# A change to a kernel

A Trainium2 kernel in raw Bass. Each change is traced through the code before it is run; then its result is given, and at the end why.

## The inputs

The reference program's inputs, by name, type and shape:

~~~text
L0_attn_x: float32 [4, 1024, 128]
L0_attn_ln_gamma: float32 [128]
L0_attn_ln_beta: float32 [128]
L0_attn_w_qkv: float32 [128, 3072]
L0_attn_w_out: float32 [1024, 128]
L0_attn_b_out: float32 [128]
L0_ffn_w_gate: float32 [352, 128]
L0_ffn_w_up: float32 [352, 128]
L0_ffn_w_down: float32 [128, 352]
~~~

## The kernel

This version passes the check below. Parts that the changes do not touch are left out, as marked.

~~~python
import itertools
from contextlib import ExitStack
import numpy as np
import concourse.bass as bass
from concourse import mybir
F32 = mybir.dt.float32
F32R = mybir.dt.float32r
I32 = mybir.dt.int32
ALU = mybir.AluOpType
ACT = mybir.ActivationFunctionType
AX = mybir.AxisListType
PART = 128
BATCH, TOKENS, D = 4, 1024, 128
HEADS, HD = 16, 64
INNER = HEADS * HD
FFN = 352
BLOCK = 16
EPS = 1e-5
SCALE = HD ** -0.5
TILES = BATCH * TOKENS // PART
TPB = TOKENS // PART
PPB = HEADS // 2
PAIRS = BATCH * PPB
JT = TOKENS // PART
CH = 512
RING = 8
STEPS = 2 * JT
HALF = TPB // 2
SETS = 3
FIRST_KEYS = 2
QUARTER = CH // 2
KSL = [(0, 128), (128, 128), (256, FFN - 256)]
GT = 4
GROUPS = TILES // GT
ROUND_C = 1.5 * 2.0 ** 22
TIES_DOWN = 1.0 - 2.0 ** -22
EXPONENT = 0x7F800000
RSQRT_SEED = 0x5F3759DF
# ... lines 39 to 41 left out
def each(scale, blocks):
    return scale[:, 0:blocks].unsqueeze(2).broadcast_to([PART, blocks, BLOCK])
def block_program(nc, ctx, x_d, gamma_d, beta_d, wqkv_d, wout_d, bout_d, wg_d, wu_d, wd_d,
                  cos_d, sin_d, ident_d, sums_d, recips_d, out_d):
    def sb(name, shape, dt=F32):
        return ctx.enter_context(nc.sbuf_tensor(name, shape, dt))
    def sem(name):
        return ctx.enter_context(nc.semaphore(name))
    resid = sb("resid", [PART, TILES, D])
# ... lines 51 to 57 left out
    bout = sb("bout", [PART, D])
    wqkv = sb("wqkv", [PART, 2, 3, PART])
    wout = sb("wout", [PART, D])
    kq = sb("kq", [PART, 4, TOKENS])
    raw, swp = [kq[:, 1], kq[:, 3]], [kq[:, 0], kq[:, 2]]
    sin_part = sb("sin_part", [PART, 2, TOKENS])
    heads = sb("heads", [PART, SETS, 2, 2, TOKENS], F32R)
    max_rows = sb("max_rows", [PART, TOKENS], F32R)
    one_rows = sb("one_rows", [PART, PART], F32R)
    mask = sb("mask", [PART, HALF])
    v = sb("v", [PART, 2, JT, PART])
    negmax = sb("negmax", [PART, 2, 2, HALF, 2])
    maxcol = sb("maxcol", [PART, 2, PART])
    probs = sb("probs", [PART, RING, 2, CH])
    first_sum = sb("first_sum", [PART, 2, 2, CH])
    psum_keys = sb("psum_keys", [PART, 2, 2, CH])
    sums = sb("sums_kept", [PART, 2, QUARTER])
    oT = sb("oT", [PART, 2, TOKENS])
# ... lines 76 to 82 stand in the diff
    qrecip = sb("qrecip", [PART, 96])
    qscale = sb("qscale", [PART, 96])
    wgT = sb("wgT", [PART, FFN])
    wuT = sb("wuT", [PART, FFN])
    wdT = sb("wdT", [PART, 3, D])
# ... lines 88 to 95 stand in the diff
    yT = xnT
    y_exp = xn[:, :, :].rearrange("p (g t) d -> p g (t d)", g=2)
    y_val = [xnT[:, g * CH:(g + 1) * CH] for g in range(GROUPS)]
    tanh_all, h_all = ([probs_flat[:, (2 * i + q) * GT * FFN:(2 * i + q + 1) * GT * FFN] for q in range(2)]
                    for i in range(2))
    hT = probs_flat[:, 4 * GT * FFN:4 * GT * FFN + GT * 3 * PART]
    h_exp = [t[:, :].rearrange("p c a n -> p (c a n)")[:, 0:GT * FFN] for t in (psum_keys, first_sum)]
    st = [ctx.enter_context(nc.psum_tensor(f"st{i}", [PART, 2, CH], F32)) for i in range(2)]
    mx = ctx.enter_context(nc.psum_tensor("mx", [PART, 2, CH], F32))
    ms = ctx.enter_context(nc.psum_tensor("ms", [PART, CH], F32))
    po = ctx.enter_context(nc.psum_tensor("po", [PART, CH], F32))
    halves = [st[0][:, c] for c in range(2)]
    gate_up, hT_banks = [mx, st[1]], [ms, po]
    ln_in, tables_in, bout_in = sem("ln_in"), sem("tables_in"), sem("bout_in")
    x_in, ffw_in = [sem(f"x{b}_in") for b in range(BATCH)], sem("ffw_in")
    step = sem("step")
    const_done, one_rows_done = sem("const_done"), sem("one_rows_done")
    bias_added = sem("bias_added")
    xn_done, xnT_ps, xnT_done = sem("xn_done"), sem("xnT_ps"), sem("xnT_done")
    wq_done, wT_ps, wT_done = sem("wq_done"), sem("wT_ps"), sem("wT_done")
    pair_in, wout_in = [sem("even_pair_in"), sem("odd_pair_in")], sem("wout_in")
    mx_full, mx_free, ms_full, ms_free = (sem(n) for n in ("mx_full", "mx_free", "ms_full", "ms_free"))
    po_copied = sem("po_copied")
    cos_done, swap_in = sem("cos_done"), [sem("swap_k_in"), sem("swap_q_in")]
    rotated, hi_done, lo_done = sem("rotated"), sem("hi_done"), sem("lo_done")
    mask_done, key_part = sem("mask_done"), sem("key_part")
    maxcol_done = sem("maxcol_done")
# ... lines 123 to 128 stand in the diff
    h_val_done, hq_done, hT_ps, hT_done = sem("h_val_done"), sem("hq_done"), sem("hT_ps"), sem("hT_done")
    down_ps, y_done, stored, pool_step = sem("down_ps"), sem("y_done"), sem("stored"), sem("pool_step")
    UNITS = (
        (("K", 0),), (("K", 1), ("S", 1)), (("K", 2), ("B", 1)), (("K", 3),),
        (("V", 0),), (("V", 1), ("S", 0)), (("O", 0), ("B", 0)), (("O", 1),))
    def target(P, kind, u):
        return P + {"K": 2, "V": 1, "O": -1, "B": int(u == 0), "S": -u}[kind]
# ... lines 136 to 138 left out
    FIRST, LAST_P = -2, PAIRS
    def batch_unit(P, d):
        if P % PPB == 5 and P < PAIRS - PPB and d in (3, 4):
            return [("X", P // PPB + 1, d - 3)]
        if P % PPB == 4 and PPB < P < PAIRS and d in (3, 4):
            return [("Y", 2 * (P // PPB - 1) + d - 3, 0)]
        return []
    def units_at(P, d):
        return [(kind, target(P, kind, u), u) for kind, u in UNITS[d]
                if 0 <= target(P, kind, u) < PAIRS] + batch_unit(P, d)
    order = [unit for P in range(FIRST, LAST_P + 1) for d in range(JT) for unit in units_at(P, d)]
    order += [("Y", GROUPS - 2, 0), ("Y", GROUPS - 1, 0)]
    order_of = {unit: n for n, unit in enumerate(order)}
    def filled(engine, unit):
        engine.wait_ge(ms_full, order_of[unit] + 1)
    def read_out(engine, unit):
# ... lines 155 to 160 stand in the diff
            if P in after:
                after[P]()
    def over_groups(group, after={}):
        for g in range(GROUPS):
            group(g, g % 2)
            if g in after:
                after[g]()
    def present(P):
        return 0 <= P < PAIRS
    block = ctx.enter_context(nc.Block())
    @block.sync
    def _(sp):
        def load_x(b):
            sp.dma_start(resid[:, b * TPB:(b + 1) * TPB, :], x_d[b].rearrange("(t p) d -> p t d", p=PART))\
              .then_inc(x_in[b], 16)
# ... lines 176 to 184 left out
        sp.dma_start(w_raw[:, 6 * D:6 * D + FFN], wd_d).then_inc(ffw_in, 16)
        def load_pair(X):
# ... lines 187 to 190 left out
            sp.dma_start(wqkv[:, X % 2, :, :],
                         wqkv_d.rearrange("d (s c) -> d s c", s=3)[:, :, w_at:w_at + PART])\
              .then_inc(pair_in[X % 2], 16)
# ... lines 194 to 209 left out
        def return_reciprocals(F, c):
# ... lines 211 to 215 left out
            for a in range(2):
                sp.dma_start(rsum[HD * a:HD * a + HD, bass.ts(c, CH)],
                             recips_d[c, a * CH:(a + 1) * CH].partition_broadcast(HD)).then_inc(recips_in, 16)
        def pair(P):
            F, L = P - 1, P + 2
# ... lines 221 to 242 left out
        for g in range(GROUPS):
            sp.wait_ge(y_done, g + 1)
            sp.dma_start(out_d[g * GT:(g + 1) * GT, :, :].rearrange("t p d -> p t d"),
                         resid[:, g * GT:(g + 1) * GT, :]).then_inc(stored, 16)
        sp.wait_ge(stored, 16 * GROUPS)
    @block.gpsimd
    def _(pool):
# ... lines 250 to 254 left out
        for a in range(2):
            nc.gpsimd.memset(one_rows[HD * a:HD * a + HALF, :].bitcast(F32), 1.0).then_inc(one_rows_done, 1)
        pool.wait_ge(one_rows_done, 2)
        def add_step(P, i):
# ... lines 259 to 261 left out
            wait(pool, exp_done, STEPS * P + i + 1)
            if jt == FIRST_KEYS + 1:
                if P > 0:
                    filled(pool, ("S", P - 1, c))
                first = probs[:, (STEPS * P + i - 1) % RING]
            else:
                pool.wait_ge(key_sum, keys_added(P, c) + jt - FIRST_KEYS - 1)
# ... lines 269 to 293 stand in the diff
            t = resid[:, b * TPB:(b + 1) * TPB, :]
            nc.gpsimd.tensor_tensor(t, t, bout[:, :].unsqueeze(1).broadcast_to([PART, TPB, D]), ALU.add)\
              .then_inc(bias_added, 1)
        def normalise(F, c):
            pool.wait_ge(recips_in, 32 * (2 * F + c) + 32)
            pool.wait_ge(po_copied, 2 * F + c + 1)
            t = oT[:, F % 2, bass.ts(c, CH)]
            nc.gpsimd.tensor_tensor(t, t, rsum[:, bass.ts(c, CH)], ALU.mult).then_inc(norm_done, 1)
        def rope_add(L, s):
            pool.wait_ge(cos_done, 4 * L + 2 * s + 2)
            pool.wait_ge(swap_in[s], 64 * L + 64)
            nc.gpsimd.tensor_tensor(raw[s], raw[s], swp[s], ALU.add).then_inc(rotated, 1)
        def rope_lo(L, s):
            pool.wait_ge(hi_done, 2 * L + s + 1)
            nc.gpsimd.tensor_tensor(heads[:, L % SETS, s, 1], raw[s], heads[:, L % SETS, s, 0].bitcast(F32), ALU.subtract)\
              .then_inc(lo_done, 1)
        def pair(P):
            F, N, L = P - 1, P + 1, P + 2
            b = (P + 3) // PPB
            for i in range(STEPS):
                if i == 0 and b < BATCH and P == max(PPB * b - 3, 0):
# ... lines 315 to 324 stand in the diff
                    rope_add(L, 0)
                if i == 9 and present(F):
                    normalise(F, 1)
                if i == 11 and present(L):
                    rope_add(L, 1)
                if i == 12 and present(L):
                    rope_lo(L, 0)
                if present(P):
                    add_step(P, i)
        round_weights()
        over_pairs(pair)
# ... lines 336 to 342 stand in the diff
        for c in range(2):
            act.wait_ge(xnT_ps, c + 1)
            nc.scalar.activation(xnT[:, bass.ts(c, CH)], halves[c], ACT.Identity, bias=beta[:, 0:1],
                                 scale=gamma[:, 0:1]).then_inc(xnT_done, 1)
        def ffn_weights():
            for m, wT in enumerate((wgT, wuT)):
                act.wait_ge(wT_ps, m + 1)
                nc.scalar.activation(wT[:, :], st[1][:, m, 0:FFN], ACT.Copy).then_inc(wT_done, 1)
            act.wait_ge(wT_ps, 3)
            nc.scalar.activation(wdT[:, 0:2, :].rearrange("p c d -> p (c d)"), halves[0][:, 0:2 * D], ACT.Copy)\
# ... lines 353 to 358 stand in the diff
                                 bias=beta[:, 0:1], scale=gamma[:, 0:1]).then_inc(ms_free, 1)
        def y_evac(g):
            filled(act, ("Y", g, 0))
            nc.scalar.activation(yT[:, g * CH:(g + 1) * CH], ms[:, :], ACT.Copy).then_inc(ms_free, 1)
        def exp(P, i):
            step_n = STEPS * P + i
            act.wait_ge(st_ps, step_n + 1)
# ... lines 366 to 372 left out
            nc.scalar.activation(probs[:, step_n % RING], st[step_n % 2][:, :], ACT.Exp, scale=SCALE)\
              .then_inc(exp_done, 1)
        def v_evac(N, u):
            filled(act, ("V", N, u))
# ... lines 377 to 383 left out
        def po_copy(F, c):
# ... lines 385 to 387 left out
            nc.scalar.activation(oT[:, F % 2, bass.ts(c, CH)], po[:, :], ACT.Copy).then_inc(po_copied, 1)
# ... lines 389 to 392 left out
        def pair(P):
            F, L = P - 1, P + 2
            for d in range(JT):
# ... lines 396 to 398 left out
                if d == 5 and present(L):
# ... lines 400 to 402 left out
                if d == 7 and present(L):
                    hi(L, 1)
                for kind, X, u in units_at(P, d):
                    if kind == "V":
                        v_evac(X, u)
                if d == 0 and present(F):
                    po_copy(F, 1)
                if d == 4 and present(P):
                    po_copy(P, 0)
                for kind, X, u in units_at(P, d):
                    if kind == "S":
                        sum_copy(X, u)
                    if kind == "X":
# ... lines 416 to 421 stand in the diff
                wait(act, gu_ps, GT * g + t + 1)
                nc.scalar.activation(tanh_all[q][:, t * FFN:(t + 1) * FFN], gate_up[t % 2][:, 0, 0:FFN], ACT.Tanh,
                                     scale=0.5).then_inc(tanh_done, 1)
        def copy_hT(g):
            kn = KSL[2][1]
            for t in range(GT):
                wait(act, hT_ps, GT * g + t + 1)
                at = t * 3 * PART
                nc.scalar.activation(hT[:, at:at + 2 * PART], hT_banks[t % 2][:, 0:2 * PART], ACT.Copy)
                nc.scalar.activation(hT[0:kn, at + 2 * PART:at + 3 * PART], hT_banks[t % 2][0:kn, 2 * PART:3 * PART],
                                     ACT.Copy).then_inc(hT_done, 1)
        def group(g, q):
            gate_tanh(g, q, (2, 3))
            if g < GROUPS - 1:
                gate_tanh(g + 1, 1 - q, (0, 1))
# ... lines 437 to 443 stand in the diff
        chain = [0]
        def link(ins):
            ins.then_inc(step, 1)
            chain[0] += 1
            dve.wait_ge(step, chain[0])
        def rsqrt(y, t, a):
            link(nc.vector.tensor_scalar(y.bitcast(I32), t.bitcast(I32), 1, None, ALU.logical_shift_right))
            link(nc.vector.tensor_scalar(y.bitcast(I32), y.bitcast(I32), -1.0, float(RSQRT_SEED),
                                         ALU.mult, ALU.add))
            for _ in range(3):
# ... lines 454 to 463 stand in the diff
            mean, var, tmp0, tmp1, tmp2, rstd = columns(b)
            me, se, mo, so = (ln_stats[:, b * TPB:(b + 1) * TPB, i] for i in (1, 2, 4, 5))
            dve.wait_ge(step, chain[0])
            link(nc.vector.tensor_tensor(mean, me, mo, ALU.add))
            link(nc.vector.tensor_scalar(mean, mean, 0.5, None, ALU.mult))
            link(nc.vector.tensor_tensor(tmp0, me, mo, ALU.subtract))
            link(nc.vector.scalar_tensor_tensor(tmp0, tmp0, 0.25, tmp0, ALU.mult, ALU.mult))
            link(nc.vector.tensor_tensor(var, se, so, ALU.add))
            link(nc.vector.scalar_tensor_tensor(var, var, 1.0 / D, tmp0, ALU.mult, ALU.add))
            link(nc.vector.tensor_scalar(tmp0, var, EPS, None, ALU.add))
        def first_root(b):
            mean, var, tmp0, tmp1, tmp2, rstd = columns(b)
            rsqrt(rstd, tmp0, tmp1)
        def second_root(b):
            mean, var, tmp0, tmp1, tmp2, rstd = columns(b)
            link(nc.vector.tensor_tensor(tmp1, rstd, rstd, ALU.mult))
            link(nc.vector.tensor_tensor(tmp0, tmp1, var, ALU.mult))
            link(nc.vector.tensor_scalar(tmp0, tmp0, EPS, None, ALU.add))
            rsqrt(tmp2, tmp0, tmp1)
            link(nc.vector.tensor_tensor(rstd, rstd, tmp2, ALU.mult))
        def blocked(y):
            return y.rearrange("p (b k) -> p b k", k=BLOCK)
        def block_scales(x, scale, blocks):
            am, sc, rs = (b[:, 0:blocks] for b in (amax, scale, qrecip))
            link(nc.vector.tensor_reduce(am, blocked(x), AX.X, ALU.max, apply_absolute_value=True))
            link(nc.vector.tensor_scalar(sc, am, 1.0 / 6.0, 1e-12, ALU.mult, ALU.max))
            link(nc.vector.reciprocal(rs, sc))
            link(nc.vector.tensor_scalar(rs, rs, TIES_DOWN, None, ALU.mult))
        def scaled(x, val, blocks):
            return nc.vector.tensor_tensor(blocked(val), blocked(x), each(qrecip, blocks), ALU.mult)
        def exponents(val, exp):
            return nc.vector.tensor_scalar(exp.bitcast(I32), val.bitcast(I32), EXPONENT, None, ALU.bitwise_and)
        def round_and_scale(val, exp, scale, blocks):
            link(nc.vector.tensor_tensor(val, val, exp, ALU.add))
            link(nc.vector.tensor_tensor(val, val, exp, ALU.subtract))
            return nc.vector.tensor_tensor(blocked(val), blocked(val), each(scale, blocks),
# ... lines 500 to 521 stand in the diff
        def quantise_weights():
            dve.wait_ge(ffw_in, 16 * 7)
            block_scales(w_raw[:, 0:W_COLS], qscale, W_COLS // BLOCK)
            link(scaled(w_raw[:, 0:W_COLS], w_quant[:, 0:W_COLS], W_COLS // BLOCK))
            link(exponents(w_quant[:, 0:W_COLS], w_work[:, 0:W_COLS]))
            rounding_constants(w_work[:, 0:W_COLS]).then_inc(w_val_done, 1)
        def row_maxima(N, u):
# ... lines 529 to 531 left out
            nc.vector.tensor_reduce(negmax[:, t // HALF, :, t % HALF, half], banks[:, :], AX.X, ALU.max, negate=True)\
              .then_inc(mx_free, 1)
        def max_columns(N, c):
            dve.wait_ge(mx_free, 16 * N + 8 * c + 8)
            nc.vector.tensor_reduce(maxcol[:, c].rearrange("p (a k) -> p a k", a=2)[:, :, 0:HALF], negmax[:, c], AX.X,
                                    ALU.min).then_inc(maxcol_done, 1)
        def spread_maxima(N, c):
# ... lines 539 to 542 left out
            nc.vector.tensor_tensor(max_rows[:, bass.ts(c, CH)].rearrange("p (t q) -> p t q", t=HALF),
                                    ms[:, 0:PART].unsqueeze(1).broadcast_to(tiles),
                                    mask[:, :].unsqueeze(2).broadcast_to(tiles), ALU.mult).then_inc(ms_free, 1)
        def first_keys(P, c, a):
# ... lines 547 to 549 left out
            nc.vector.tensor_reduce(first_sum[:, c, a], probs[:, 0:FIRST_KEYS, a].rearrange("p r n -> p n r"), AX.X,
                                    ALU.add).then_inc(key_part, 1)
        def rope_parts(L, u):
# ... lines 553 to 558 left out
            nc.vector.tensor_tensor(raw[s][:, part], ms[:, :], cos[:, part], ALU.mult).then_inc(cos_done, 1)
            nc.vector.tensor_tensor(sin_part[:, s, part], ms[:, :], sin[:, part], ALU.mult).then_inc(ms_free, 1)
        def reciprocals(F, c):
            dve.wait_ge(sums_in, 16 * (2 * F + c) + 16)
            nc.vector.reciprocal(spread[:, c, :], spread[:, c, :]).then_inc(recip_done, 1)
        def accumulate(F, u):
# ... lines 565 to 567 left out
            if F % PPB == 0:
                dve.wait_ge(bias_added, F // PPB + 1)
            first = (F // PPB) * TPB + HALF * u
            t = resid[:, first:first + HALF, :].rearrange("p t d -> p (t d)")
            nc.vector.tensor_tensor(t, ms[:, :], t, ALU.add).then_inc(ms_free, 1)
        def pair(P):
            F = P - 1
            for d in range(JT):
# ... lines 576 to 581 left out
                for kind, X, u in units_at(P, d):
                    if kind == "K":
                        rope_parts(X, u)
                    if kind == "B":
                        spread_maxima(X, u)
                    if kind == "O" and present(P):
                        accumulate(X, u)
                if present(P) and d in (1, 3, 5, 6):
                    first_keys(P, d // HALF, int(d in (3, 6)))
                if d == 3 and present(F) and present(P):
                    reciprocals(F, 1)
                if d == 7 and present(P):
                    reciprocals(P, 0)
                if present(P):
# ... lines 596 to 669 stand in the diff
        dve.wait_ge(key_sum, keys_added(PAIRS, 0))
        dve.wait_ge(pv_ps, STEPS * PAIRS)
        def gated(g, q):
            wait(dve, hT_ps, GT * (g - 1))
            for t in range(GT):
                e, h = tanh_all[q][:, t * FFN:(t + 1) * FFN], h_all[q][:, t * FFN:(t + 1) * FFN]
                gate, up = gate_up[t % 2][:, 0], gate_up[t % 2][:, 1]
                if t == 2 and g > 1:
                    add_residual(g - 2, q)
                wait(dve, tanh_done, GT * g + t + 1)
                link(nc.vector.scalar_tensor_tensor(h, e, 1.0, gate[:, 0:FFN], ALU.add, ALU.mult))
                nc.vector.scalar_tensor_tensor(h, h, 0.5, up[:, 0:FFN], ALU.mult, ALU.mult).then_inc(h_done, 1)
# ... lines 682 to 687 stand in the diff
            block_scales(h_all[q], h_scale[:, q], GT * FFN // BLOCK)
            link(scaled(h_all[q], h_all[q], GT * FFN // BLOCK))
            link(exponents(h_all[q], h_exp[q]))
            if g < GROUPS - 1:
                rounding_constants(h_exp[q]).then_inc(h_val_done, 1)
            else:
                link(rounding_constants(h_exp[q]))
                round_and_scale(h_all[q], h_exp[q], h_scale[:, q], GT * FFN // BLOCK).then_inc(h_own_done, 1)
        def add_residual(g, q):
            wait(dve, down_ps, g + 1)
# ... lines 698 to 705 stand in the diff
    def _(pe):
        mm = nc.tensor.matmul
        pe.wait_ge(ln_in, 48)
        pe.wait_ge(const_done, 1)
        pe.wait_ge(one_rows_done, 2)
        for c in range(2):
            pe.wait_ge(xn_done, HALF * c + HALF)
            for t in range(HALF):
                last = nc.tensor.transpose(halves[c][:, bass.ts(t, PART)], xn[:, HALF * c + t, :], ident[:, :])
            last.then_inc(xnT_ps, 1)
        def ffn_weights():
            pe.wait_ge(wq_done, 1)
            pe.wait_ge(xnT_done, 2)
            for m in range(2):
                for c, (k0, kn) in enumerate(KSL):
                    last = nc.tensor.transpose(st[1][:, m, k0:k0 + kn], w_quant[0:kn, (3 * m + c) * D:(3 * m + c + 1) * D],
                                               ident[0:kn, 0:kn])
                last.then_inc(wT_ps, 1)
            for c, (k0, kn) in enumerate(KSL):
                last = nc.tensor.transpose(halves[0][0:kn, c * D:(c + 1) * D], w_quant[:, 6 * D + k0:6 * D + k0 + kn],
                                           ident[:, :])
            last.then_inc(wT_ps, 1)
        def bank(unit):
            wait(pe, ms_free, order_of[unit])
        def scores(P, i):
# ... lines 731 to 742 left out
            for n, (stationary, moving) in enumerate(terms):
                for a in range(2):
                    rows = slice(HD * a, HD * a + HD)
                    last = mm(st[step_n % 2][:, a], stationary[rows], moving[rows], start=(n == 0), stop=(n == 3))
            last.then_inc(st_ps, 1)
        def times_v(step_n):
# ... lines 749 to 755 left out
            for a in range(2):
                last = mm(po[HD * a:HD * a + HD, :], v[:, P % 2, jt, HD * a:HD * a + HD],
                          probs[:, step_n % RING, a], start=(jt == 0), stop=(jt == JT - 1))
            last.then_inc(pv_ps, 1)
        def batch(X):
            return xnT[:, (X // PPB) * TOKENS:(X // PPB + 1) * TOKENS]
        def project_v(N, u):
            bank(("V", N, u))
            pe.wait_ge(pair_in[N % 2], 16 * (N // 2 + 1))
            for t in range(HALF):
                last = mm(ms[:, bass.ts(t, PART)], batch(N)[:, bass.ts(HALF * u + t, PART)], wqkv[:, N % 2, 2, :],
                          start=True, stop=True)
            last.then_inc(ms_full, 1)
# ... lines 769 to 778 left out
        def max_scores(N, u):
# ... lines 780 to 790 left out
            for a in range(2):
                rows = slice(HD * a, HD * a + HD)
                last = mm(banks[:, a, :], heads[rows, N % SETS, 1, 0, bass.ts(t, PART)],
                          heads[rows, N % SETS, 0, 0, bass.ts(half, CH)], start=True, stop=True)
            last.then_inc(mx_full, 1)
# ... lines 796 to 799 left out
        def softmax_sums(F, c):
# ... lines 801 to 803 left out
            for part in (first_sum, psum_keys):
                for j in range(4):
                    a, quarter = j // 2, bass.ts(j % 2, QUARTER)
                    last = mm(ms[32 * j:32 * j + 32, 0:QUARTER], ones[:, 0:32], part[:, c, a, quarter],
                              start=part is first_sum, stop=part is psum_keys)
            last.then_inc(ms_full, 1)
        def output_projection(F, u):
# ... lines 811 to 813 left out
            for t in range(HALF):
                last = mm(ms[:, bass.ts(t, D)], oT[:, F % 2, bass.ts(HALF * u + t, PART)], wout[:, :],
                          start=True, stop=True)
            last.then_inc(ms_full, 1)
# ... lines 818 to 847 left out
        def transpose_xn(b, c):
            bank(("X", b, c))
            pe.wait_ge(xn_done, TPB * b + HALF * c + HALF)
            for t in range(HALF):
                last = nc.tensor.transpose(ms[:, bass.ts(t, PART)], xn[:, HALF * c + t, :], ident[:, :])
            last.then_inc(ms_full, 1)
        def transpose_y(g):
            bank(("Y", g, 0))
            pe.wait_ge(yq_done, g + 1)
            for t in range(GT):
                last = nc.tensor.transpose(ms[:, bass.ts(t, PART)], y_val[g][:, bass.ts(t, D)], ident[:, :])
            last.then_inc(ms_full, 1)
        over_pairs(pair, {-2: ffn_weights})
        pe.wait_ge(mx_free, 16 * PAIRS)
        pe.wait_ge(po_copied, 2 * PAIRS)
        def gate_and_up(g, q, tiles):
            read_out(pe, ("Y", g, 0))
            for t in tiles:
                wait(pe, h_done, GT * g + t - 1)
                for half, wT in ((0, wgT), (1, wuT)):
                    last = mm(gate_up[t % 2][:, half, 0:FFN], yT[:, g * CH + t * PART:g * CH + (t + 1) * PART], wT[:, :],
                              start=True, stop=True)
                last.then_inc(gu_ps, 1)
        def transpose_h(g, q, t):
            wait(pe, hT_done, GT * g + t - 1)
            for c, (k0, kn) in enumerate(KSL):
                last = nc.tensor.transpose(hT_banks[t % 2][0:kn, c * PART:(c + 1) * PART],
                                           h_all[q][:, t * FFN + k0:t * FFN + k0 + kn], ident[:, :])
            last.then_inc(hT_ps, 1)
        def down(g, q):
            if g == GROUPS - 1:
                pe.wait_ge(h_own_done, 1)
            else:
                wait(pe, hq_done, g + 1)
            transpose_h(g, q, 0)
            transpose_h(g, q, 1)
            for t in range(GT):
                wait(pe, hT_done, GT * g + t + 1)
                for c, (k0, kn) in enumerate(KSL):
                    at = (3 * t + c) * PART
                    last = mm(halves[q][:, t * D:(t + 1) * D], hT[0:kn, at:at + PART], wdT[0:kn, c, :],
                              start=(c == 0), stop=(c == 2))
                if t + 2 < GT:
                    transpose_h(g, q, t + 2)
            last.then_inc(down_ps, 1)
        def group(g, q):
            gate_and_up(g, q, (2, 3))
            if g < GROUPS - 1:
                gate_and_up(g + 1, 1 - q, (0, 1))
            if g > 0:
                down(g - 1, 1 - q)
        def last_output():
            for u in range(2):
                output_projection(PAIRS - 1, u)
            read_out(pe, ("O", PAIRS - 1, 1))
        def last_y(g):
# ... lines 904 to 910 stand in the diff
def rope_tables():
    inv = (1.0 / np.float32(10000.0) ** (np.arange(0, HD, 2, dtype=np.float32) / np.float32(HD))).astype(np.float32)
    ang = np.arange(TOKENS, dtype=np.float32)[None, :] * inv[:, None]
    c, s = np.cos(ang).astype(np.float32), np.sin(ang).astype(np.float32)
    return np.concatenate([c, c, c, c]), np.concatenate([s, -s, s, -s])
def kernel(**inputs):
    import numpy as _np
# ... lines 918 to 937 left out
~~~

## The check

Each version is built for the chip and then run in the instruction-level simulator with its race detector on. The run must end, and the outputs must be finite and agree with the reference within bounds. A version can fail by a data race, a semaphore race, a deadlock, NaN or inf, wrong values, a read of memory that it has not written, or a refusal by the build. The simulator fills memory that was never written with NaN and refuses most reads of bytes that still belong to an earlier tile.

## Change 1, to the kernel above

~~~diff
--- before.py
+++ after.py
@@ -76,7 +76,8 @@
     rsum = sb("rsum", [PART, TOKENS])
     spread = sb("spread", [PART, 2, TOKENS // PART])
     xn = sb("xn", [PART, TPB, D])
-    ln_columns = sb("ln_columns", [PART, 12 * TILES])
+    ln_columns = sb("ln_columns", [PART, 13 * TILES])
+    y_recip = sb("y_recip", [PART, 2, CH // BLOCK])
     y_scale = sb("y_scale", [PART, 2, CH // BLOCK])
     h_scale = sb("h_scale", [PART, 2, GT * FFN // BLOCK])
     amax = sb("amax", [PART, 96])
@@ -88,8 +89,8 @@
     flat = "p a n -> p (a n)"
     probs_flat = probs[:, :].rearrange("p r a n -> p (r a n)")
     ln_stats = ln_columns[:, 0:6 * TILES].rearrange("p (t s) -> p t s", s=6)
-    ln_mean, ln_var, ln_tmp0, ln_tmp1, ln_tmp2, ln_rstd = (ln_columns[:, (6 + i) * TILES:(7 + i) * TILES]
-                                                           for i in range(6))
+    ln_mean, ln_var, ln_tmp0, ln_tmp1, ln_tmp2, ln_rstd, ln_shift = (
+        ln_columns[:, (6 + i) * TILES:(7 + i) * TILES] for i in range(7))
     W_COLS = 6 * D + FFN
     w_raw, w_quant = probs_flat[:, 0:2 * TOKENS], probs_flat[:, 2 * TOKENS:4 * TOKENS]
     w_work = psum_keys[:, :].rearrange("p c a n -> p (c a n)")
@@ -123,6 +124,9 @@
     st_ps, exp_done, pv_ps, key_sum = sem("st_ps"), sem("exp_done"), sem("pv_ps"), sem("key_sum")
     recip_done, norm_done = sem("recip_done"), sem("norm_done")
     sums_out, sums_in, recips_out, recips_in = (sem(n) for n in ("sums_out", "sums_in", "recips_out", "recips_in"))
+    stats_done, roots_begun, seeds_done, rstd_done = (sem(n) for n in ("stats_done", "roots_begun", "seeds_done",
+                                                                       "rstd_done"))
+    y_normalised, y_recip_done, y_scaled = sem("y_normalised"), sem("y_recip_done"), sem("y_scaled")
     w_val_done, y_val_done, yq_done = sem("w_val_done"), sem("y_val_done"), sem("yq_done")
     h_own_done = sem("h_own_done")
     gu_ps, tanh_done, h_done = sem("gu_ps"), sem("tanh_done"), sem("h_done")
@@ -155,6 +159,9 @@
         engine.wait_ge(ms_free, order_of[unit] + 1)
     def keys_added(P, c):
         return (JT - FIRST_KEYS - 1) * (2 * P + c)
+    ATTENTION_ROWS = slice(TPB, TILES)
+    def batch_rows(b):
+        return slice(b * TPB, (b + 1) * TPB)
     def over_pairs(pair, after={}):
         for P in range(FIRST, LAST_P + 1):
             pair(P)
@@ -269,25 +276,89 @@
                 first = psum_keys[:, c]
             nc.gpsimd.tensor_tensor(psum_keys[:, c], first, probs[:, (STEPS * P + i) % RING], ALU.add)\
               .then_inc(key_sum, 1)
-        def round_and_scale(val, exp, scale, blocks, step):
+        chain = [0]
+        def link(ins):
+            ins.then_inc(pool_step, 1)
+            chain[0] += 1
+            pool.wait_ge(pool_step, chain[0])
+        def round_and_scale(val, exp, scale, blocks):
             b3 = val.rearrange("p (b k) -> p b k", k=BLOCK)
-            nc.gpsimd.tensor_tensor(val, val, exp, ALU.add).then_inc(pool_step, 1)
-            pool.wait_ge(pool_step, step + 1)
-            nc.gpsimd.tensor_tensor(val, val, exp, ALU.subtract).then_inc(pool_step, 1)
-            pool.wait_ge(pool_step, step + 2)
+            link(nc.gpsimd.tensor_tensor(val, val, exp, ALU.add))
+            link(nc.gpsimd.tensor_tensor(val, val, exp, ALU.subtract))
             return nc.gpsimd.tensor_tensor(b3, b3, each(scale, blocks),
                                            ALU.mult)
-        rounds = itertools.count(0, 2)
         def round_weights():
             pool.wait_ge(w_val_done, 1)
-            round_and_scale(w_quant[:, 0:W_COLS], w_work[:, 0:W_COLS], qscale, W_COLS // BLOCK, next(rounds))\
-                .then_inc(wq_done, 1)
+            round_and_scale(w_quant[:, 0:W_COLS], w_work[:, 0:W_COLS], qscale, W_COLS // BLOCK).then_inc(wq_done, 1)
+        def scale_y(g):
+            pool.wait_ge(y_recip_done, g + 1)
+            y = y_val[g].rearrange("p (b k) -> p b k", k=BLOCK)
+            nc.gpsimd.tensor_tensor(y, y, each(y_recip[:, g % 2], CH // BLOCK), ALU.mult).then_inc(y_scaled, 1)
         def round_y(g):
             pool.wait_ge(y_val_done, g + 1)
-            round_and_scale(y_val[g], y_exp[:, g % 2], y_scale[:, g % 2], CH // BLOCK, next(rounds)).then_inc(yq_done, 1)
+            round_and_scale(y_val[g], y_exp[:, g % 2], y_scale[:, g % 2], CH // BLOCK).then_inc(yq_done, 1)
         def round_h(g, q):
             pool.wait_ge(h_val_done, g + 1)
-            round_and_scale(h_all[q], h_exp[q], h_scale[:, q], GT * FFN // BLOCK, next(rounds)).then_inc(hq_done, 1)
+            round_and_scale(h_all[q], h_exp[q], h_scale[:, q], GT * FFN // BLOCK).then_inc(hq_done, 1)
+        def variance(rows, statistics, root):
+            pool.wait_ge(stats_done, statistics)
+            mean, var, tmp0, tmp1 = (m[:, rows] for m in (ln_mean, ln_var, ln_tmp0, ln_tmp1))
+            me, se, mo, so = (ln_stats[:, rows, i] for i in (1, 2, 4, 5))
+            link(nc.gpsimd.tensor_tensor(mean, me, mo, ALU.add))
+            link(nc.gpsimd.tensor_scalar(mean, mean, 0.5, None, ALU.mult))
+            link(nc.gpsimd.tensor_tensor(tmp0, me, mo, ALU.subtract))
+            link(nc.gpsimd.tensor_tensor(tmp0, tmp0, tmp0, ALU.mult))
+            link(nc.gpsimd.tensor_scalar(tmp0, tmp0, 0.25, None, ALU.mult))
+            link(nc.gpsimd.tensor_tensor(var, se, so, ALU.add))
+            link(nc.gpsimd.tensor_scalar(var, var, 1.0 / D, None, ALU.mult))
+            link(nc.gpsimd.tensor_tensor(var, var, tmp0, ALU.add))
+            nc.gpsimd.tensor_scalar(tmp0, var, EPS, None, ALU.add).then_inc(roots_begun, 1)
+            pool.wait_ge(roots_begun, root)
+        def newton(y, rows, root):
+            t, a = ln_tmp0[:, rows], ln_tmp1[:, rows]
+            pool.wait_ge(seeds_done, root)
+            for _ in range(3):
+                link(nc.gpsimd.tensor_tensor(a, y, y, ALU.mult))
+                link(nc.gpsimd.tensor_tensor(a, a, t, ALU.mult))
+                link(nc.gpsimd.tensor_scalar(a, a, -0.5, 1.5, ALU.mult, ALU.add))
+                link(nc.gpsimd.tensor_tensor(y, y, a, ALU.mult))
+        def twice(rows, root):
+            tmp0, tmp1 = ln_tmp0[:, rows], ln_tmp1[:, rows]
+            newton(ln_rstd[:, rows], rows, root - 1)
+            link(nc.gpsimd.tensor_tensor(tmp1, ln_rstd[:, rows], ln_rstd[:, rows], ALU.mult))
+            link(nc.gpsimd.tensor_tensor(tmp0, tmp1, ln_var[:, rows], ALU.mult))
+            nc.gpsimd.tensor_scalar(tmp0, tmp0, EPS, None, ALU.add).then_inc(roots_begun, 1)
+            pool.wait_ge(roots_begun, root)
+        def shift(rows):
+            link(nc.gpsimd.tensor_tensor(ln_shift[:, rows], ln_mean[:, rows], ln_rstd[:, rows], ALU.mult))
+            nc.gpsimd.tensor_scalar(ln_shift[:, rows], ln_shift[:, rows], -1.0, None, ALU.mult).then_inc(rstd_done, 1)
+        def attention_norm(P, i):
+            rows = ATTENTION_ROWS
+            if (P, i) == (1, 6):
+                variance(rows, BATCH - 1, 1)
+            if (P, i) == (1, 14):
+                twice(rows, 2)
+            if (P, i) == (2, 14):
+                newton(ln_tmp2[:, rows], rows, 2)
+                link(nc.gpsimd.tensor_tensor(ln_rstd[:, rows], ln_rstd[:, rows], ln_tmp2[:, rows], ALU.mult))
+                shift(rows)
+        def ffn_norm(P, i):
+            b = P // PPB - 1
+            if b < 0:
+                return
+            if (P % PPB, i) == (1, 6):
+                variance(batch_rows(b), BATCH + b, b + 3)
+            if (P % PPB, i) == (1, 14):
+                newton(ln_rstd[:, batch_rows(b)], batch_rows(b), b + 3)
+                shift(batch_rows(b))
+            if (P % PPB, i) == (2, 12):
+                scale_y(2 * b)
+            if (P % PPB, i) == (3, 2):
+                scale_y(2 * b + 1)
+            if (P % PPB, i) == (3, 5):
+                round_y(2 * b)
+            if (P % PPB, i) == (3, 12):
+                round_y(2 * b + 1)
         def add_bias(b):
             pool.wait_ge(bout_in, 16)
             pool.wait_ge(xn_done, TPB * (b + 1))
@@ -315,10 +386,9 @@
                     add_bias(b)
                 if i == 1 and present(N):
                     rope_lo(N, 1)
-                if i == 8 and P % PPB == 3 and P > PPB:
-                    round_y(2 * (P // PPB) - 1)
-                if i == 14 and P % PPB == 2 and P > PPB:
-                    round_y(2 * (P // PPB) - 2)
+                if present(P):
+                    attention_norm(P, i)
+                    ffn_norm(P, i)
                 if i == 2 and present(F):
                     normalise(F, 0)
                 if i == 7 and present(L):
@@ -336,7 +406,18 @@
         def group(g, q):
             if g < GROUPS - 1:
                 round_h(g, q)
-        over_groups(group, {2: lambda: round_y(GROUPS - 2), 3: lambda: round_y(GROUPS - 1)})
+        def last_variance():
+            variance(batch_rows(BATCH - 1), 2 * BATCH - 1, BATCH + 2)
+        def last_roots():
+            newton(ln_rstd[:, batch_rows(BATCH - 1)], batch_rows(BATCH - 1), BATCH + 2)
+            shift(batch_rows(BATCH - 1))
+        def last_scaled():
+            scale_y(GROUPS - 2)
+            scale_y(GROUPS - 1)
+        def last_rounded():
+            round_y(GROUPS - 2)
+            round_y(GROUPS - 1)
+        over_groups(group, {0: last_variance, 1: last_roots, 2: last_scaled, 3: last_rounded})
     @block.scalar
     def _(act):
         act.wait_ge(ln_in, 48)
@@ -353,6 +434,25 @@
               .then_inc(wT_done, 1)
             kn = KSL[2][1]
             nc.scalar.activation(wdT[0:kn, 2, :], halves[0][0:kn, 2 * D:3 * D], ACT.Copy).then_inc(wT_done, 1)
+        def normalise_x(b, c):
+            act.wait_ge(rstd_done, 1)
+            if b > 1:
+                filled(act, ("X", b - 1, 1))
+                act.wait_ge(yq_done, 2 * b - 2)
+            else:
+                act.wait_ge(xnT_ps, 2)
+            for t in range(HALF * c, HALF * c + HALF):
+                j = b * TPB + t
+                nc.scalar.activation(xn[:, t, :], resid[:, j, :], ACT.Identity, bias=ln_shift[:, j:j + 1],
+                                     scale=ln_rstd[:, j:j + 1]).then_inc(xn_done, 1)
+        def normalise_y(g):
+            b = g // 2
+            act.wait_ge(rstd_done, b + 2)
+            filled(act, ("V", PPB * b + PPB - 1, 1))
+            for t in range(GT):
+                j = g * GT + t
+                nc.scalar.activation(y_val[g][:, t * D:(t + 1) * D], resid[:, j, :], ACT.Identity,
+                                     bias=ln_shift[:, j:j + 1], scale=ln_rstd[:, j:j + 1]).then_inc(y_normalised, 1)
         def x_evac(b, c):
             filled(act, ("X", b, c))
             nc.scalar.activation(xnT[:, b * TOKENS + c * CH:b * TOKENS + (c + 1) * CH], ms[:, :], ACT.Identity,
@@ -416,6 +516,10 @@
                         x_evac(X, u)
                     if kind == "Y":
                         y_evac(X)
+                if P % PPB == 4 and P < PAIRS - PPB and d in (0, 2):
+                    normalise_x(P // PPB + 1, d // 2)
+                if P % PPB == 2 and PPB < P < PAIRS and d in (0, 2):
+                    normalise_y(2 * (P // PPB - 1) + d // 2)
         over_pairs(pair)
         def gate_tanh(g, q, tiles):
             for t in tiles:
@@ -437,7 +541,10 @@
             if g > 0:
                 copy_hT(g - 1)
         gate_tanh(0, 0, (0, 1))
-        over_groups(group, {3: lambda: y_evac(GROUPS - 2), 4: lambda: y_evac(GROUPS - 1)})
+        def last_normalised():
+            normalise_y(GROUPS - 2)
+            normalise_y(GROUPS - 1)
+        over_groups(group, {2: last_normalised, 4: lambda: y_evac(GROUPS - 2), 5: lambda: y_evac(GROUPS - 1)})
         copy_hT(GROUPS - 1)
     @block.vector
     def _(dve):
@@ -454,10 +561,13 @@
                 link(nc.vector.scalar_tensor_tensor(a, y, -0.5, y, ALU.mult, ALU.mult))
                 link(nc.vector.tensor_tensor(a, a, t, ALU.mult))
                 link(nc.vector.scalar_tensor_tensor(y, a, 1.5, y, ALU.add, ALU.mult))
-        def tile_statistics(b):
+        def tile_statistics(b, done):
             for t in range(b * TPB, (b + 1) * TPB):
-                nc.vector.bn_stats(ln_stats[:, t, :], resid[:, t, :]).then_inc(step, 1)
-            chain[0] += TPB
+                last = nc.vector.bn_stats(ln_stats[:, t, :], resid[:, t, :])
+                if t % TPB < TPB - 1:
+                    last.then_inc(step, 1)
+            last.then_inc(done, 1)
+            chain[0] += TPB - 1
         def columns(b):
             return (m[:, b * TPB:(b + 1) * TPB] for m in (ln_mean, ln_var, ln_tmp0, ln_tmp1, ln_tmp2, ln_rstd))
         def variance(b):
@@ -500,22 +610,17 @@
                                            ALU.mult)
         def rounding_constants(exp):
             return nc.vector.tensor_scalar(exp, exp, 1.0, ROUND_C, ALU.max, ALU.mult)
-        def normalise_x(b):
-            if b > 1:
-                filled(dve, ("X", b - 1, 1))
-                dve.wait_ge(yq_done, 2 * b - 2)
-            elif b == 1:
-                dve.wait_ge(xnT_ps, 2)
+        def normalise_first():
             for t in range(TPB):
-                j = b * TPB + t
-                nc.vector.tensor_scalar(xn[:, t, :], resid[:, j, :], ln_mean[:, j:j + 1], ln_rstd[:, j:j + 1],
+                nc.vector.tensor_scalar(xn[:, t, :], resid[:, t, :], ln_mean[:, t:t + 1], ln_rstd[:, t:t + 1],
                                         ALU.subtract, ALU.mult).then_inc(xn_done, 1)
         dve.wait_ge(x_in[0], 16)
-        tile_statistics(0)
+        tile_statistics(0, step)
+        chain[0] += 1
         variance(0)
         first_root(0)
         second_root(0)
-        normalise_x(0)
+        normalise_first()
         dve.wait_ge(ln_in, 48)
         nc.vector.tensor_tensor(mask[:, :], ident[:, 0:HALF], ident[:, HD:HD + HALF], ALU.add).then_inc(mask_done, 1)
         dve.wait_ge(mask_done, 1)
@@ -596,74 +701,61 @@
                     next_batch(P, d)
                     finished_batch(P, d)
         def next_batch(P, d):
-            b = (P + 5) // PPB
-            if b >= BATCH:
-                return
-            if P % PPB == 3:
-                if d == 4:
-                    dve.wait_ge(x_in[b], 16)
-                    tile_statistics(b)
-                if d == 5:
-                    variance(b)
-                if d == 7:
-                    first_root(b)
-            if P % PPB == 4:
-                if d == 4:
-                    second_root(b)
-                if d == 7:
-                    normalise_x(b)
+            if (P, d) in ((0, 5), (0, 7), (1, 0)):
+                b = ((0, 5), (0, 7), (1, 0)).index((P, d)) + 1
+                dve.wait_ge(x_in[b], 16)
+                tile_statistics(b, stats_done)
+                dve.wait_ge(step, chain[0])
+            if (P, d) == (1, 5):
+                seed(ln_rstd, ATTENTION_ROWS, 1)
+            if (P, d) == (2, 5):
+                seed(ln_tmp2, ATTENTION_ROWS, 2)
         def finished_batch(P, d):
             b = P // PPB - 1
             if b < 0:
                 return
-            if P % PPB == 1:
-                if d == 0:
-                    read_out(dve, ("O", PPB * b + PPB - 1, 1))
-                    tile_statistics(b)
-                if d == 4:
-                    variance(b)
-                    first_root(b)
-                if d == 7:
-                    normalise_y(2 * b)
-            if P % PPB == 2:
-                if d == 0:
-                    scale_y(2 * b)
-                if d == 4:
-                    exponents_y(2 * b)
-                    normalise_y(2 * b + 1)
-                if d == 5:
-                    scale_y(2 * b + 1)
-                if d == 7:
-                    exponents_y(2 * b + 1)
-        def normalise_y(g):
-            filled(dve, ("V", PPB * (g // 2) + PPB - 1, 1))
-            for t in range(GT):
-                j = g * GT + t
-                nc.vector.tensor_scalar(y_val[g][:, t * D:(t + 1) * D], resid[:, j, :], ln_mean[:, j:j + 1],
-                                        ln_rstd[:, j:j + 1], ALU.subtract, ALU.mult).then_inc(step, 1)
-            chain[0] += GT
-        def scale_y(g):
+            if (P % PPB, d) == (1, 0):
+                read_out(dve, ("O", PPB * b + PPB - 1, 1))
+                tile_statistics(b, stats_done)
+                dve.wait_ge(step, chain[0])
+            if (P % PPB, d) == (1, 5):
+                seed(ln_rstd, batch_rows(b), b + 3)
+            if (P % PPB, d) in ((2, 4), (2, 7)):
+                reciprocals_y(2 * b + int(d == 7))
+            if (P % PPB, d) in ((3, 0), (3, 4)):
+                exponents_y(2 * b + int(d == 4))
+        def seed(y, rows, root):
+            dve.wait_ge(roots_begun, root)
+            y, t = y[:, rows].bitcast(I32), ln_tmp0[:, rows].bitcast(I32)
+            link(nc.vector.tensor_scalar(y, t, 1, None, ALU.logical_shift_right))
+            nc.vector.tensor_scalar(y, y, -1.0, float(RSQRT_SEED), ALU.mult, ALU.add).then_inc(seeds_done, 1)
+        def reciprocals_y(g):
+            dve.wait_ge(y_normalised, GT * (g + 1))
             if g >= 2:
                 dve.wait_ge(yq_done, g - 1)
-            dve.wait_ge(step, chain[0])
-            block_scales(y_val[g], y_scale[:, g % 2], CH // BLOCK)
-            link(scaled(y_val[g], y_val[g], CH // BLOCK))
+            am, sc, rs = amax[:, 0:CH // BLOCK], y_scale[:, g % 2], y_recip[:, g % 2]
+            link(nc.vector.tensor_reduce(am, blocked(y_val[g]), AX.X, ALU.max, apply_absolute_value=True))
+            link(nc.vector.tensor_scalar(sc, am, 1.0 / 6.0, 1e-12, ALU.mult, ALU.max))
+            link(nc.vector.reciprocal(rs, sc))
+            nc.vector.tensor_scalar(rs, rs, TIES_DOWN, None, ALU.mult).then_inc(y_recip_done, 1)
         def exponents_y(g):
+            dve.wait_ge(y_scaled, g + 1)
             if g // 2 + 1 < BATCH:
                 filled(dve, ("X", g // 2 + 1, 1))
             link(exponents(y_val[g], y_exp[:, g % 2]))
             rounding_constants(y_exp[:, g % 2]).then_inc(y_val_done, 1)
-        def last_batch_statistics():
+        def last_statistics():
             for u in range(2):
                 accumulate(PAIRS - 1, u)
             read_out(dve, ("O", PAIRS - 1, 1))
-            tile_statistics(BATCH - 1)
-            variance(BATCH - 1)
-            first_root(BATCH - 1)
-        def last_batch_y(g):
-            normalise_y(g)
-            scale_y(g)
-            exponents_y(g)
+            tile_statistics(BATCH - 1, stats_done)
+            dve.wait_ge(step, chain[0])
+        def last_reciprocals():
+            reciprocals_y(GROUPS - 2)
+            reciprocals_y(GROUPS - 1)
+        def last_exponents():
+            exponents_y(GROUPS - 2)
+            exponents_y(GROUPS - 1)
         quantise_weights()
         over_pairs(pair)
         dve.wait_ge(exp_done, STEPS * PAIRS)
@@ -682,6 +774,14 @@
             if g == 0:
                 reciprocals(PAIRS - 1, 1)
                 filled(dve, ("S", PAIRS - 1, 1))
+            if g == 1:
+                last_statistics()
+            if g == 2:
+                seed(ln_rstd, batch_rows(BATCH - 1), BATCH + 2)
+            if g == 3:
+                last_reciprocals()
+            if g == 4:
+                last_exponents()
             wait(dve, h_done, GT * g + GT)
             if g > 1:
                 dve.wait_ge(hq_done, g - 1)
@@ -698,8 +798,7 @@
             t = resid[:, g * GT:(g + 1) * GT, :]
             nc.vector.tensor_tensor(t, halves[q].rearrange("p (t d) -> p t d", t=GT), t, ALU.add)\
               .then_inc(y_done, 1)
-        over_groups(gated, {1: last_batch_statistics, 2: lambda: last_batch_y(GROUPS - 2),
-                            3: lambda: last_batch_y(GROUPS - 1)})
+        over_groups(gated)
         add_residual(GROUPS - 2, 0)
         add_residual(GROUPS - 1, 1)
     @block.tensor
@@ -904,7 +1003,7 @@
             transpose_y(g)
             read_out(pe, ("Y", g, 0))
         gate_and_up(0, 0, (0, 1))
-        over_groups(group, {1: last_output, 3: lambda: last_y(GROUPS - 2), 4: lambda: last_y(GROUPS - 1)})
+        over_groups(group, {1: last_output, 4: lambda: last_y(GROUPS - 2), 5: lambda: last_y(GROUPS - 1)})
         down(GROUPS - 1, 1)
 _INS = ['L0_attn_x', 'L0_attn_ln_gamma', 'L0_attn_ln_beta', 'L0_attn_w_qkv', 'L0_attn_w_out',
         'L0_attn_b_out', 'L0_ffn_w_gate', 'L0_ffn_w_up', 'L0_ffn_w_down']
~~~

### Trace

1. The hunks in order.
- SBUF: `ln_columns` grows to 13*32 columns and `y_recip` [128,2,32] is new; `ln_shift` is column block 12.
- Seven semaphores are added. `ATTENTION_ROWS` = rows 8..31; `batch_rows(b)`.
- Pool gets `link`, `scale_y`, `variance`, `newton`, `twice`, `shift`, and two schedules keyed on (P,i). `round_y` moves to P%8==3. The tail gets four hooks.
- ACT gets `normalise_x`, `normalise_y`, and a tail hook after group 2. `y_evac` moves to after groups 4 and 5.
- DVE: `tile_statistics` takes a semaphore; `normalise_first`, `seed`, `reciprocals_y` and `exponents_y` are reworked; the tail work moves inside `gated`.
- PE: `last_y` moves to after groups 4 and 5.

2. Space. Growth is 128 + 256 = 384 bytes per partition. The visible tensors, including resid 16384, heads 49152, kq 16384, probs 32768, the inferred xnT 16384 and tables 8192, come to about 205 KiB against 208 KiB usable. Some declarations are left out (51 to 57), but a plausible gamma, beta, ident, ones, xnT, cos and sin set is already in that sum: near 209,800 bytes against about 212,800. The growth fits on that reading.

3. Step counting. `tile_statistics(b, done)` puts seven increments on `step` and the eighth on `done`; `chain[0] += TPB - 1` adds 7. For batch 0, `done` is `step`, so 8 arrive and `chain[0] += 1` follows. `variance(0)` then waits for all eight. Does a `stats_done` wait cover the first seven writes? The Vector queue is strict FIFO by the Trainium skill's PSUM page, and after the statistics every Vector read of them is gone except for batch 0. Cross-engine, the eighth increment follows the other seven on that in-order pipeline.

4. `stats_done` values. DVE raises it at (0,5), (0,7), (1,0): 1, 2, 3. Then P=9, 17, 25: 4, 5, 6. The tail gives 7. Pool waits for 3, then BATCH+b = 4, 5, 6, then 2*4-1 = 7. These match.

5. Roots. `roots_begun`: attention variance 1, `twice` 2, then b+3 = 3, 4, 5, and the tail 6. Seeds are 1 and 2, then b+3, then 6. `twice(rows, 2)` calls newton with 1; (2,14) uses 2. `rstd_done`: 1 for attention, then 2, 3, 4, 5; `normalise_y` waits for b+2, which is 5 at g=6,7. All match, and each semaphore has one incrementing engine.

6. Arithmetic. Newton makes a = y*y*t, then -0.5a+1.5, then y*a: the former iteration. The second root uses rstd²·var+EPS in `tmp0`, seeds `tmp2`, and multiplies into rstd. `shift` = -mean*rstd and ACT computes rstd*x + shift. Only rounding differs. In this arithmetic each dependent Pool op passes through `link` or a wait on `roots_begun`, so the warning that Q7 cores are not ordered between Pool instructions does not bite here. Pool operands are all SBUF.

7. Could an early batch wait hang? Attention: DVE (1,5) needs roots 1 from Pool (1,6), placed before `add_step(1,6)`, so only exponentials up to step 5 are needed. Pool (1,14) needs the seed from DVE (1,5). DVE (2,5) needs Pool (1,14). Pool (2,14) needs DVE (2,5). ACT at P=4 needs `rstd_done` 1. The order always points backwards. `x_in[2]` and `x_in[3]` are now wanted at (0,7) and (1,0); the lines that call `load_x` are left out, so whether SP issues all loads up front is not visible.

8. xn ownership. ACT at P=4 writes xn after `xnT_ps` 2. At P=12 it waits for X(1,1) filled and `yq_done` 2, given by Pool (11,12). At P=20 it waits for 4, given at P=19. `xn_done` goes 8 by DVE, then 16, 24, 32 by ACT; ACT's first increment follows `xnT_ps`, which itself needed 8, so the increments of two engines are ordered. PE's X at P=5 d=3 wants 12, given at P=4 d=0. `add_bias(1)` at P=5 waits for 16, so ACT's reads of resid precede the bias.

9. Reuse of statistic rows. For batch 1 at P=17, DVE `seed` overwrites `ln_rstd` rows that ACT read at P=4. Is that ordered? Pool's `add_bias(1)` waited for `xn_done` 16 before `roots_begun` 4, and the seed waits for 4. `ln_shift` is overwritten by Pool itself after the same wait. Row 0..7 values used by `normalise_first` precede `stats_done` 4 on the same queue.

10. y path, b=0. ACT (10,0) and (10,2) raise `y_normalised` to 4 and 8 after `filled` on V(7,1), the last PE read of that xnT part. DVE (10,4) waits for 4, (10,7) for 8. Pool (10,12) waits for recip 1, (11,2) for 2. DVE (11,0) and (11,4) wait for `y_scaled` 1 and 2. Pool (11,5) and (11,12) round. PE's Y(0) at P=12 d=3 follows. For g=2, DVE waits for `yq_done` 1, which frees `y_recip[0]` and `y_scale[0]` together. For g=5 at P=26..27 it is `yq_done` 4. No forward wait appears.

11. Reuse of `amax`: every reader of it passes `link` before the next `tensor_reduce`. In `reciprocals_y` the unlinked final op writes `y_recip`, read only by Pool behind `y_recip_done`.

12. Tail, groups 0 to 2. `last_statistics` now sits inside `gated(1)`, before `h_val_done` 2. It needs PE `last_output`, after PE group 1. That group needs h_done up to 8 (the t loop of `gated(1)`, already issued) and `hq_done` 1 from `round_h(0)`, which precedes `last_variance` in Pool. ACT copies hT(0) in group 1. So it proceeds. `gated(2)` seeds after roots 6; Pool does `round_h(1)`, which serves PE `down(1)`, before `last_roots` waits for seed 6.

13. Tail, groups 3 to 5. ACT normalises after group 2: `y_normalised` 24+8 = 32. `gated(3)` waits for 28 and 32; Pool `last_scaled` follows `round_h(2)`, so `down(2)` is fed. `gated(4)` waits for `y_scaled` 7, 8; Pool `last_rounded` follows `round_h(3)`, so `down(3)` is fed. PE `last_y(6)` after group 4 matches ACT `y_evac(6)` after group 4; group 5's `gate_and_up(6, ...)` comes later. Y(7) after group 5 serves group 6. Bank `ms` is free of hT then, since `down` waits for `hT_done` of all its tiles.

14. Finite differences in rounding may flip a few quantised values, but no block-level error follows; the tolerance is not printed.

15. Weighing: no fault is found in counts, ordering or aliasing. The riskiest new access is ACT writing xn at P=12 over `y_exp`, closed by `act.wait_ge(yq_done, 2 * b - 2)`. The residual doubts are the unseen `load_x` calls and the unprinted declarations. The forecast is a pass.

Verdict before the run: it passes the check (chance of passing: 85 in 100).

### Result

The version passed the check.

## Why change 1 passed

A near version deadlocked:

~~~text
DeadlockException: Deadlock detected!
simulate(): machine quiescent with 30 timeline(s) still parked — deadlock:
  core 0 I-1184: parked on SemWait { wait: SyncWait { sync_type: semaphore, id: 164, ant_name: Some("y_done"), wait_mode: sem_ge_imm, wait_value: Some(1), wait_reg: None }, receive_overhead_ns: 0 }
  core 0 I-19529: parked on SemWait { wait: SyncWait { sync_type: semaphore, id: 124, ant_name: Some("ms_free"), wait_mode: sem_ge_imm, wait_value: Some(395), wait_reg: None }, receive_overhead_ns: 12 }
[cut]
~~~

From that version to this one:

~~~diff
--- before.py
+++ after.py
@@ -1004,5 +1004,5 @@
             read_out(pe, ("Y", g, 0))
         gate_and_up(0, 0, (0, 1))
-        over_groups(group, {0: last_output, 4: lambda: last_y(GROUPS - 2), 5: lambda: last_y(GROUPS - 1)})
+        over_groups(group, {1: last_output, 4: lambda: last_y(GROUPS - 2), 5: lambda: last_y(GROUPS - 1)})
         down(GROUPS - 1, 1)
 _INS = ['L0_attn_x', 'L0_attn_ln_gamma', 'L0_attn_ln_beta', 'L0_attn_w_qkv', 'L0_attn_w_out',
~~~

The fragile place is where `last_output` sits in the PE queue. Its second projection needs the `ms` bank back, and only `accumulate(PAIRS - 1, 0)` on DVE frees it. That call is in `last_statistics`, run by `gated` at `if g == 1:` after its tile loop. The loop waits for `tanh_done` of group 1, tiles 2 and 3, so ACT needs `gu_ps` for them, and PE issues them in `group(1)`.

With hook key 1, PE issues `gate_and_up(1, q, (2, 3))` first, so the loop ends and the bank is freed.

With key 0, PE stops in `last_output` before `group(1)`. The message shows an instruction parked on `ms_free` at 395. Counting `order` gives 384 pair units, 6 X and 6 Y before the last two, so ("O", 31, 1) has index 395. The parked wait is therefore likely its `bank`: it needs the first projection read. DVE cannot reach that read, ACT gets neither tile 2 nor tile 3 of group 1, and `y_done` never reaches 1, as the other printed line shows. The message names no engine and is cut.

The deciding rule comes from the code: each engine runs its stream in order, so a wait may not stand ahead of the instruction that leads to its own increment.

On a chip. No chip run of this version is shown, and a pass in the simulator leaves that open.

The trace in hindsight. The forecast was right. Step 12 decided it: `last_statistics` "needs PE `last_output`, after PE group 1", and that group needs `h_done` 8, which the tile loop of `gated(1)` supplies, and `hq_done` 1 from `round_h(0)`. Recounted, both hold. Step 15 ranked another access as riskiest, yet step 12 had closed this one. Step 2 rested partly on left-out declarations and inferred sizes; step 7 left the `load_x` calls open. The passing run settles for the simulator that the kernel fits and that the inputs arrive; it also settles the tolerance doubt of step 14 for the test's inputs.

To carry over. When tail work is moved into another engine's per-group function, check that the producer's hook comes after the tiles that the consumer's loop must finish before it reaches the read.
